# A change to a kernel

A Trainium2 kernel in raw Bass. Each change is traced through the code before it is run; then its result is given, and at the end why.

## The inputs

From the reference program:

~~~python
kernel_name = 'mk_xattn_ffn_d1_seqx_r4_f5fc03'
~~~

The reference program's inputs, by name, type and shape:

~~~text
x: float32 [8, 256, 512]
ctx_2048: float32 [8, 256, 512]
L0_xattn_Wi: float32 [1536, 16]
L0_xattn_bi: float32 [16]
L0_xattn_Wf: float32 [1536, 16]
L0_xattn_bf: float32 [16]
L0_xattn_ln_scale: float32 [512]
L0_ffn_gate_up_packed: int32 [2816, 64]
L0_ffn_gate_up_scales: float16 [4, 2816]
L0_ffn_down_packed: int32 [512, 176]
L0_ffn_down_scales: float16 [11, 512]
~~~

## The kernel

This version passes the check below. Parts that the changes do not touch are left out, as marked.

~~~python
from contextlib import ExitStack
import concourse.bass as bass
from concourse import mybir
F32 = mybir.dt.float32
F16 = mybir.dt.float16
I32 = mybir.dt.int32
ALU = mybir.AluOpType
ACT = mybir.ActivationFunctionType
AX = mybir.AxisListType
P = 128
B, S, E, NH = 8, 256, 512, 16
DH = E // NH
PAIRS = B // 2
TT = 2 * S // P
KT = E // P
HG = P // DH
I = 1408
FT = I // P
GU = 2 * FT
NW = E // 8
DW = I // 8
BLKS = 2
UNITS = 2 * KT
PX = 1024.0
EPS_LN = 1e-5
EPS = 1e-6
FP4_SCALE = 16384.0
SIGN_MASK = 0x80008000 - (1 << 32)
MAGN_MASK = 0x0E000E00
VAR_MAX = 1e38
RSQRT_START = float(0x5F3759DF)
GROWS = DH + NH
SCORES_AT = tuple(2 * u + 1 for u in range(UNITS))
SCORES = {h: u for u, h in enumerate(SCORES_AT)}
EXPS = {h - 2: u for u, h in enumerate(SCORES_AT) if u}
MASKS = {0: 0, **EXPS}
# ... lines 37 to 43 stand in the diff
PARTS = ((0, 1), (2,), (3,))
BEFORE_TURNS, BEFORE_BACK = 5, 5
GU_PREP = {0: range(5), 1: range(5, 7), 2: range(7, 9), 3: range(9, FT)}
DN_PREP = {6: range(4), 7: range(4, 8), 8: range(8, FT)}
DN_WORDS_AT = 2
class Chain:
    def __init__(self, eng, sem):
        self.eng, self.sem, self.per, self.n, self.base = eng, sem, None, 0, 0
    def start(self, p):
        if self.per is None and self.n:
            self.per = self.n
        self.base = 0 if self.per is None else p * self.per
# ... lines 56 to 64 left out
def xattn_ffn(nc, x, ctx, Wi, bi, Wf, bf, ln_scale, gu_packed, gu_scales, dn_packed, dn_scales, out):
# ... lines 66 to 68 left out
    negm_dram = nc.dram_tensor("negm_dram", (2 * NH, S), F32, kind="Internal").ap()
    es = ExitStack()
    with es:
        def sb(name, shape, dt=F32):
            return es.enter_context(nc.sbuf_tensor(name, shape, dt))
        def sem(name):
            return es.enter_context(nc.semaphore(name))
# ... lines 76 to 78 left out
        bias_col = sb("bias_col", [GROWS, 1])
        ln_row = sb("ln_row", [P, E])
        w_gate = sb("w_gate", [P, 3 * KT, GROWS])
        gu_val = sb("gu_val", [P, GU, KT, P], F16)
        w_down = sb("w_down", [P, FT, E])
        gu_scale = sb("gu_scale", [P, KT * GU])
        dn_scale = sb("dn_scale", [P, FT * KT])
        sc_raw = sb("sc_raw", [KT * GU, P], F16)
        dsc_raw = sb("dsc_raw", [FT * KT, P], F16)
        x_sb = sb("x_sb", [P, TT, E])
        x_res = sb("x_res", [P, TT, E])
        ctx_sb = sb("ctx_sb", [P, TT, E])
# ... lines 91 to 99 stand in the diff
        later = sb("later", [P, 2, HG, DH + 1])
        decay = sb("decay", [P, 2, NH])
        yT = sb("yT", [P, 2, KT, TT * P], F16)
        ffn = sb("ffn", [P, 8, TT * P])
        th = sb("th", [P, 2, TT * P])
        hT = sb("hT", [P, FT, TT * P])
        gates = negm[0:NH, 0].rearrange("q h s -> q (h s)").rearrange("q (g s) -> q g s", g=2)
        am = negm[0:NH, 1].rearrange("q h s -> q (h s)").rearrange("q (g s) -> q g s", g=2)
        lf = negm[0:NH, 2:4].rearrange("q u h s -> q (u h s)").rearrange("q (g s) -> q g s", g=4)
        nm = sb("nm", [NH, TT * P])
        aT = sb("aT", [P, 2, 2 * NH])
        floor = sb("floor", [P, 2, 2, NH])
# ... lines 112 to 116 left out
        vmean = sb("vmean", [P, 2, TT * NH])
        hn = sb("hn", [P, 4, TT * NH])
        hr = sb("hr", [P, TT * NH])
# ... lines 120 to 123 left out
            "p (o w) -> p o w", o=GU)
        dn_words = th[:].rearrange("p a b -> p (a b)").bitcast(I32)[:, 0:KT * DW].rearrange(
            "p (o w) -> p o w", o=KT)
        bits = yT[:].rearrange("p a b c -> p (a b c)").bitcast(I32)
        gu_bits = hT[:].rearrange("p a b -> p (a b)").bitcast(I32).rearrange(
            "p (o w i) -> p o w i", o=GU, i=4)
        gu_fp4 = hT[:].rearrange("p a b -> p (a b)").bitcast(F16).rearrange(
            "p (o k) -> p o k", o=GU)
        dn_bits = ffn[:].rearrange("p a b -> p (a b)").bitcast(I32)[:, 0:KT * 4 * DW].rearrange(
            "p (o w i) -> p o w i", o=KT, i=4)
        dn_fp4 = ffn[:].rearrange("p a b -> p (a b)").bitcast(F16)[:, 0:KT * I].rearrange(
            "p (o g w i h) -> p o i g w h", o=KT, g=FT, i=4, h=2)
# ... lines 136 to 142 stand in the diff
        po = es.enter_context(nc.psum_tensor("po", [P, 512], F32))
        pm = pq[:, 2]
        def spare(q, h):
            if isinstance(q, int) and q == PAIRS - 1:
                return h % 2 == 1
            return h == 0 or h % 2 == 1 and h >= SPARE
        def bank(q, h, g):
            if spare(q, h):
                return pq[:, g] if g < 3 else po[:]
            return pf[:, g]
        def bank_y(p, n):
            if isinstance(p, int) and p == 0:
                return pq[:, n % 2]
            return pq[:, 2] if n % 2 == 0 else po[:]
# ... lines 157 to 165 left out
        const_ready = sem("const_ready")
# ... lines 167 to 181 left out
        var1_ready = sem("var1_ready")
        rstd1_ready = sem("rstd1_ready")
        xn_ready = sem("xn_ready")
        vmean_ready = sem("vmean_ready")
        v_ready = sem("v_ready")
        xT_done = sem("xT_done")
        xT_read = sem("xT_read")
        g_done = sem("g_done")
        absf_ready = sem("absf_ready")
        softp_ready = sem("softp_ready")
        nm_ready = sem("nm_ready")
        am_ready = sem("am_ready")
# ... lines 194 to 200 stand in the diff
        state_ready = sem("state_ready")
        later_ready = sem("later_ready")
        o_whole = sem("o_whole")
        exp_done = sem("exp_done")
        mask_done = sem("mask_done")
        prod_done = sem("prod_done")
        pv_done = sem("pv_done")
        o_read = sem("o_read")
        osq_ready = sem("osq_ready")
        oscaled = sem("oscaled")
        hvar_ready = sem("hvar_ready")
        ols_ready = sem("ols_ready")
# ... lines 213 to 220 left out
        t_ready = sem("t_ready")
        tsum_ready = sem("tsum_ready")
        acc_ready = sem("acc_ready")
# ... lines 224 to 235 left out
        def _(sp):
            def load_ctx(p):
                if not (isinstance(p, int) and p == 0):
# ... lines 239 to 244 left out
            def load_xg(p, q):
                if q is not None:
                    sp.wait_ge(acc_ready, 4 * FT * q + 4 * FT)
                elif p > 0:
# ... lines 249 to 260 left out
            def spread_negm(p):
                sp.wait_ge(nm_ready, p + 1)
                take_wait(sp)
                if not (isinstance(p, int) and p == 0):
# ... lines 265 to 277 left out
            def load_units(units):
                for u in units:
                    hg, b = u // 2, u % 2
                    r = b * NH + hg * HG
                    sp.dma_start(negm[:, u % 4].rearrange("q h s -> q (h s)"),
                                 negm_dram[r:r + HG, :].rearrange("h s -> (h s)").partition_broadcast(P)
# ... lines 284 to 311 left out
            for i, w in enumerate((Wi, Wf)):
                sp.dma_start(w_gate[:, :, i * DH:i * DH + NH], w.rearrange("(k q) h -> q k h", q=P)
                             ).then_inc(s_const, 16)
            for i, v in enumerate((bi, bf)):
                sp.dma_start(bias_col[i * DH:i * DH + NH], v.rearrange("(h o) -> h o", o=1)
# ... lines 317 to 326 left out
                iteration(p, p - 1, p + 1)
            iteration(PAIRS - 1, PAIRS - 2, None)
            iteration(None, PAIRS - 1, None)
        @block.gpsimd
        def _(pool):
            def setup():
                pool.memset(ident[:], 0.0).then_inc(const_ready, 1)
                pool.wait_ge(const_ready, 1)
                pool.affine_select(out=ident[:], in_=ident[:], compare_op=ALU.not_equal, fill=1.0, base=0,
                                   pattern=[[-1, P]], channel_multiplier=1).then_inc(const_ready, 1)
                pool.wait_ge(const_ready, 2)
# ... lines 338 to 355 stand in the diff
            def centre_v(p):
                pool.wait_ge(vmean_ready, p + 1)
                pool.wait_ge(s_ctx, 16 * p + 16)
                if not (isinstance(p, int) and p == 0):
                    pool.wait_ge(pv_done, UNITS * p)
                for tt in range(TT):
                    m = vmean[:, 1, tt * NH:(tt + 1) * NH].unsqueeze(2).to_broadcast([P, NH, DH])
                    pool.tensor_tensor(v_sb[:, tt, :, 0:DH],
                                       ctx_sb[:, tt].rearrange("q (h d) -> q h d", d=DH), m, ALU.add
                                       ).then_inc(v_ready, 1)
# ... lines 366 to 383 stand in the diff
                for tt in range(TT):
                    pool.wait_ge(osq_ready, 2 * p + 1 + tt // 2)
                    o = tok[:, tt, :, 0:DH]
                    pool.tensor_tensor(o, o, ln_row[:].rearrange("q (h d) -> q h d", d=DH), ALU.mult
                                       ).then_inc(ols_ready, 1)
                pool.wait_ge(s_x, 16 * p + 16)
                for tt in range(TT):
                    pool.wait_ge(oscaled, TT * p + tt + 1)
                    xt = x_sb[:, tt].rearrange("q (h d) -> q h d", d=DH)
                    pool.tensor_tensor(xt, xt, tok[:, tt, :, 0:DH], ALU.add).then_inc(x1_ready, 1)
            def norm2(p):
                pool.wait_ge(var2_ready, p + 1)
                pool.tensor_tensor(rs[:, 1], vv[:, 1], neghalf[:, 0:TT], ALU.pow).then_inc(rstd2_ready, 1)
            def sum_t(q, h):
                pool.wait_ge(t_ready, 4 * FT * q + 2 * h + 2)
                t = ffn[:, 2 * (h % 2)]
                pool.tensor_tensor(t, t, ffn[:, 2 * (h % 2) + 1], ALU.add).then_inc(tsum_ready, 1)
            def gated(q, j):
                pool.wait_ge(acc_ready, 4 * FT * q + 4 * j + 4)
                pool.wait_ge(gg_ready, FT * q + j + 1)
                pool.tensor_tensor(hT[:, j], ffn[:, 6 + j % 2], th[:, j % 2], ALU.mult
                                   ).then_inc(h_ready, 1)
            def down(q, part):
                pool.wait_ge(ms_ready, 3 * q + part + 1)
                c = slice(PARTS[part][0], PARTS[part][-1] + 1)
# ... lines 409 to 441 left out
            centre_v(0)
            iteration(0, None, 1)
            for p in range(1, PAIRS - 1):
                iteration(p, p - 1, p + 1)
            iteration(PAIRS - 1, PAIRS - 2, None)
            iteration(None, PAIRS - 1, None)
        @block.scalar
        def _(act):
            chain = Chain(act, act_g)
            def read_xT(p, half):
                for m in range(half * KT, half * KT + KT):
# ... lines 453 to 460 stand in the diff
                chain.start(p)
                act.wait_ge(absf_ready, p + 1)
                chain.link(act.activation(lf[:, 1], lf[:, 0], ACT.Exp, scale=-1.0))
                act.activation(lf[:, 2], lf[:, 1], ACT.Ln, bias=1.0).then_inc(softp_ready, 1)
            def floors(p):
                act.wait_ge(aT_ready, p + 1)
                if not (isinstance(p, int) and p == 0):
                    act.wait_ge(hvar_ready, p)
                act.activation(floor[:].rearrange("q b c h -> q c b h"),
                               pm[:, 4 * NH:8 * NH].rearrange("q (c b h) -> q c b h", c=2, b=2),
                               ACT.Exp).then_inc(floor_ready, 1)
                act.activation(decay[:].rearrange("q b h -> q (b h)"), pm[:, 8 * NH:10 * NH], ACT.Exp
                               ).then_inc(floor_ready, 1)
            def exps(p, u):
                hg, b = u // 2, u % 2
                act.wait_ge(s_negm[u % 4], 32 * p + 16 * (u // 4) + 16)
                act.wait_ge(aT_ready, p + 1)
                if u >= 2:
                    act.wait_ge(pv_done, UNITS * p + u - 1)
                elif not (isinstance(p, int) and p == 0):
                    act.wait_ge(hvar_ready, p)
# ... lines 482 to 488 stand in the diff
                hg, b = u // 2, u % 2
                act.wait_ge(pv_done, UNITS * p + u + 1)
                act.activation(tok[:, 2 * b:2 * b + 2, hg * HG:(hg + 1) * HG, :].rearrange(
                                   "q c h d -> q c (h d)"),
                               po[:, 0:2 * HG * (DH + 1)].rearrange("q (c n) -> q c n", c=2),
                               ACT.Copy).then_inc(o_read, 1)
            def squares(p, b):
                act.wait_ge(o_whole, UNITS * p + UNITS - 1 + b)
                act.wait_ge(pv_done, UNITS * p + UNITS - 1 + b)
                g = slice(b * 2 * NH, (b + 1) * 2 * NH)
                act.activation(osq[:, g], tok[:].rearrange("q t h d -> q (t h) d")[:, g, 0:DH], ACT.Square
                               ).then_inc(osq_ready, 1)
            def read_yT(p):
                for n in range(KT):
                    act.wait_ge(yT_done, KT * p + n + 1)
                    if n == 0 and not (isinstance(p, int) and p == 0):
                        act.wait_ge(pu_done, 8 * FT * p)
                    act.activation(yT[:, 0, n], bank_y(p, n), ACT.Copy).then_inc(yh_ready, 1)
            def scale_t(q, h):
                o = h // 2 + h % 2 * FT
                if h >= 2:
                    act.wait_ge(acc_ready, 4 * FT * q + 2 * h - 3)
                for g in range(2):
                    act.wait_ge(pu_done, 8 * FT * q + 4 * h + g + 1)
                    act.activation(ffn[:, 2 * (h % 2) + g], bank(q, h, g), ACT.Copy,
                                   scale=gu_scale[:, g * GU + o:g * GU + o + 1]).then_inc(t_ready, 1)
            def tanh(q, j):
                act.wait_ge(acc_ready, 4 * FT * q + 4 * j + 2)
# ... lines 517 to 547 left out
            def iteration(p, q, n):
                for h in range(GU):
                    if q is not None:
                        scale_t(q, h)
                    elif h % 2 == 0 and h > 0:
# ... lines 553 to 591 left out
            iteration(0, None, 1)
            for p in range(1, PAIRS - 1):
                iteration(p, p - 1, p + 1)
            iteration(PAIRS - 1, PAIRS - 2, None)
            iteration(None, PAIRS - 1, None)
        @block.tensor
        def _(pe):
            def turn_x(p, half):
                first = isinstance(p, int) and p <= 1
                for m in range(half * KT, half * KT + KT):
                    n = TURNS[m]
# ... lines 603 to 609 stand in the diff
                    if m == KT:
                        pe.wait_ge(xn_ready, p + 1)
                    if m >= 2:
                        pe.wait_ge(xT_read, 2 * KT * p + m - 1)
                    for tt in range(TT):
                        c = slice((n % KT) * P, (n % KT + 1) * P)
                        src = xg[:, tt, c] if n < KT else ctx_sb[:, tt, c]
                        last = pe.transpose(pq[:, m % 2, tt * P:(tt + 1) * P], src, ident[:])
                    last.then_inc(xT_done, 1)
            def gate_sums(p):
                pe.wait_ge(xT_read, 2 * KT * (p + 1))
                if isinstance(p, int) and p == 0:
                    pe.wait_ge(wg_ready, 1)
                elif not (isinstance(p, int) and p == 1):
                    pe.wait_ge(yh_ready, KT * p)
                    pe.wait_ge(yl_ready, KT * p)
                for k in range(2 * KT):
                    last = pe.matmul(pm[0:GROWS, :], w_gate[:, k], xT[:, k],
                                     start=(k == 0), stop=(k == 2 * KT - 1))
                last.then_inc(g_done, 1)
            def turn_back(p):
                pe.wait_ge(am_ready, 2 * p + 2)
                take_wait(pe)
                for w in range(2):
                    for c in range(2):
                        for b in range(2):
                            k = (2 * (2 * w + c) + b) * NH
                            last = pe.transpose(pm[:, k:k + NH], am[:, w, b * S + c * P:b * S + (c + 1) * P],
                                                ident[0:NH, 0:NH])
                for b in range(2):
# ... lines 640 to 661 stand in the diff
                    pe.wait_ge(t_ready, 4 * FT * q + 2)
                pe.matmul(pq[:, 1, 0:HG * (DH + 1)], ctx_sb[:, 2 * b, hg * P:(hg + 1) * P],
                          vw[:, u % 2].rearrange("q h d -> q (h d)"), start=True, stop=True
                          ).then_inc(st_done, 1)
            def values(p, q, u):
                hg, b = u // 2, u % 2
                if u == 0 and q is not None:
                    pe.wait_ge(acc_ready, 4 * FT * q + 2)
                if u == 0:
                    pe.wait_ge(v_ready, TT * p + TT)
                if u > 0:
# ... lines 673 to 684 stand in the diff
                          ).then_inc(pv_done, 1)
            def turn_y(p):
                pe.wait_ge(yn_ready, p + 1)
# ... lines 688 to 694 stand in the diff
                    if n >= 2:
                        pe.wait_ge(yh_ready, KT * p + n - 1)
                        pe.wait_ge(yl_ready, KT * p + n - 1)
                    for tt in range(TT):
                        last = pe.transpose(bank_y(p, n)[:, tt * P:(tt + 1) * P],
                                            yn[:, tt, n * P:(n + 1) * P], ident[:])
                    last.then_inc(yT_done, 1)
            def ffn_up(q, h):
                if h == 0:
                    pe.wait_ge(yh_ready, KT * q + KT)
                    pe.wait_ge(yl_ready, KT * q + KT)
                prev = h - 1 if h and spare(q, h - 1) == spare(q, h) else h - 2
                if spare(q, h) and h == 0:
                    pe.wait_ge(xT_read, 2 * KT * (q + 2))
                    pe.wait_ge(floor_ready, 2 * (q + 2))
# ... lines 710 to 716 stand in the diff
                    if spare(q, h) and (prev < 0 or not spare(q, prev)):
                        pass
                    elif prev < 0 or spare(q, prev) != spare(q, h):
                        pe.wait_ge(o_ready, TT * q + g + 1)
                    elif g < 2:
                        pe.wait_ge(t_ready, 4 * FT * q + 2 * prev + 1 + g)
                    else:
                        pe.wait_ge(acc_ready, 4 * FT * q + 2 * prev - 1 + g)
                    for part in range(2):
                        last = pe.matmul(bank(q, h, g), gu_val[:, h // 2 + h % 2 * FT, g], yT[:, part, g],
                                         start=(part == 0), stop=(part == 1))
                    last.then_inc(pu_done, 1)
            def down(q, tt, js):
                if tt == 0 and js[0] == 0:
                    pe.wait_ge(t_ready, 4 * FT * (q + 1) - 2)
                if tt == 2 and js[0] == 0:
                    pe.wait_ge(acc_ready, 4 * FT * (q + 1) - 2)
                for j in js:
                    if tt == 0:
                        pe.wait_ge(h_ready, FT * q + j + 1)
                    last = pe.matmul(pf[:, tt], hT[:, j, tt * P:(tt + 1) * P], w_down[:, j],
                                     start=(j == 0), stop=(j == FT - 1))
                if js[-1] == FT - 1:
                    last.then_inc(dn_done, 1)
            def prepare(j):
                if j == 0:
                    pe.wait_ge(const_ready, 6)
# ... lines 744 to 747 left out
                for n in GU_PREP.get(j, ()):
# ... lines 749 to 753 left out
                    for o in range(2):
                        for g in range(KT):
                            k = (o * KT + g) * P
                            last = pe.transpose(
# ... lines 758 to 760 left out
                    last.then_inc(gut_done, 1)
                for n in DN_PREP.get(j, ()):
# ... lines 763 to 767 left out
                    for o in range(KT):
                        last = pe.transpose(
                            pf[:, n % 4, o * P:(o + 1) * P],
                            dn_f32[:, o, n * P:(n + 1) * P],
                            ident[:])
                    last.then_inc(dnt_done, 1)
            def iteration(p, q, n):
                for h in range(GU):
                    if q is not None:
                        ffn_up(q, h)
                    elif h % 2 == 0 and h > 0:
# ... lines 779 to 792 stand in the diff
                    down(q, 2, range(BEFORE_TURNS))
                if n is not None:
                    turn_x(n, 0)
                if p is not None and q is not None:
                    turn_y(p)
                if n is not None:
                    turn_x(n, 1)
                    gate_sums(n)
                if q is not None:
                    down(q, 2, range(BEFORE_TURNS, FT))
                    down(q, 3, range(BEFORE_BACK))
# ... lines 804 to 809 left out
            pe.wait_ge(const_ready, 6)
# ... lines 811 to 822 left out
        def _(dve):
# ... lines 824 to 835 left out
                    return
                g1.wait()
                dve.tensor_scalar(vv[:, 0], mv[:, 0, :, 1], EPS_LN, None, ALU.add).then_inc(var1_ready, 1)
            def norm1(p):
                dve.wait_ge(rstd1_ready, p + 1)
                for tt in range(TT):
                    last = dve.tensor_scalar(xg[:, tt], xg[:, tt], mv[:, 0, tt, 0:1], rs[:, 0, tt:tt + 1],
                                             ALU.subtract, ALU.mult)
                last.then_inc(xn_ready, 1)
            def v_means(p):
                dve.wait_ge(s_ctx, 16 * p + 16)
# ... lines 847 to 861 stand in the diff
                if isinstance(p, int) and p == 0:
                    dve.wait_ge(s_const, 16 * 7)
                f = slice(DH, DH + NH)
                g2.link(dve.tensor_scalar(gates[:, 1], pm[f, :], bias_col[f], None, ALU.add))
                dve.scalar_tensor_tensor(lf[:, 0], gates[:, 1], -1.0, gates[:, 1], ALU.mult, ALU.max
                                         ).then_inc(absf_ready, 1)
                g2.link(dve.tensor_scalar(gates[:, 0], pm[0:NH, :], bias_col[0:NH], None, ALU.add))
            def scans(p):
                dve.wait_ge(softp_ready, p + 1)
                g2.link(dve.scalar_tensor_tensor(lf[:, 3], gates[:, 1], 0.0, lf[:, 2], ALU.min, ALU.subtract))
                batches = slice(0, S), slice(S, 2 * S)
# ... lines 873 to 882 left out
                if not (isinstance(p, int) and p == 0):
                    dve.wait_ge(s_nm, 16 * p)
                dve.tensor_scalar(nm[:], lf[:, 2], -1.0, None, ALU.mult).then_inc(nm_ready, 1)
                dve.wait_ge(nm_ready, p + 1)
                for b in range(2):
                    c = slice(b * S + P, (b + 1) * S)
                    g2.inc(dve.tensor_scalar(lf[:, 0, c], nm[:, c], nm[:, b * S + P - 1:b * S + P], None,
                                             ALU.subtract))
                g2.wait()
                dve.scalar_tensor_tensor(am[:, 1], lf[:, 2], -1.0, lf[:, 1], ALU.mult, ALU.subtract
                                         ).then_inc(am_ready, 1)
# ... lines 894 to 907 stand in the diff
                dve.tensor_tensor(state[:, u % 2], pq[:, 1, 0:HG * (DH + 1)].rearrange(
                    "q (h d) -> q h d", h=HG), own_rows[:], ALU.mult).then_inc(state_ready, 1)
            def later_part(p, u):
                hg, b = u // 2, u % 2
                dve.wait_ge(pv_done, UNITS * p + u + 1)
                if u == 0:
                    dve.wait_ge(floor_ready, 2 * p + 2)
                dve.tensor_tensor(later[:, u % 2], pq[:, 1, HG * (DH + 1):2 * HG * (DH + 1)].rearrange(
                                      "q (h d) -> q h d", h=HG),
                                  decay[:, b, hg * HG:(hg + 1) * HG].unsqueeze(2).to_broadcast(
                                      [P, HG, DH + 1]), ALU.mult).then_inc(later_ready, 1)
            def add_later(p, u):
                hg, b = u // 2, u % 2
                dve.wait_ge(o_read, UNITS * p + u + 1)
                dve.wait_ge(later_ready, UNITS * p + u + 1)
                o = tok[:, 2 * b + 1, hg * HG:(hg + 1) * HG, :]
                dve.tensor_tensor(o, o, later[:, u % 2], ALU.add).then_inc(o_whole, 1)
            def post(p):
# ... lines 926 to 929 left out
                link(dve.scalar_tensor_tensor(hn[:, 0], sums[:, :, DH], -1.0, sums[:, :, DH],
                                              ALU.mult, ALU.max))
# ... lines 932 to 934 left out
                link(dve.tensor_tensor(hn[:, 2], hn[:, 1], hn[:, 1], ALU.mult))
                dve.wait_ge(osq_ready, 2 * p + 2)
                link(dve.tensor_reduce(hn[:, 0], osq, AX.X, ALU.add))
                link(dve.tensor_scalar(hn[:, 1], hn[:, 0], 1.0 / DH, None, ALU.mult))
                dve.scalar_tensor_tensor(hn[:, 3], hn[:, 2], EPS, hn[:, 1], ALU.mult, ALU.add
# ... lines 940 to 944 left out
                link(dve.tensor_scalar(hr[:].bitcast(I32), hn[:, 0].bitcast(I32), -1.0, RSQRT_START,
                                       ALU.mult, ALU.add))
                for _ in range(3):
                    link(dve.tensor_tensor(hn[:, 0], hr[:], hr[:], ALU.mult))
                    link(dve.scalar_tensor_tensor(hn[:, 1], hn[:, 0], -0.5, hn[:, 3], ALU.mult, ALU.mult))
                    link(dve.scalar_tensor_tensor(hr[:], hn[:, 1], 1.5, hr[:], ALU.add, ALU.mult))
                for tt in range(TT):
                    dve.wait_ge(ols_ready, TT * p + tt + 1)
                    o = tok[:, tt, :, 0:DH]
                    r = hr[:, tt * NH:(tt + 1) * NH].unsqueeze(2).to_broadcast([P, NH, DH])
                    dve.tensor_tensor(o, o, r, ALU.mult).then_inc(oscaled, 1)
# ... lines 956 to 961 left out
            def norm2(p):
                dve.wait_ge(rstd2_ready, p + 1)
                po_steps.link(dve.tensor_scalar(rk[:], rs[:, 1], PX, None, ALU.mult))
                for tt in range(TT):
                    last = dve.tensor_scalar(yn[:, tt].rearrange("q (w i h) -> q w h i", i=4, h=2),
                                             x_sb[:, tt].rearrange("q (w h i) -> q w h i", i=4, h=2),
                                             mv[:, 1, tt, 0:1], rk[:, tt:tt + 1], ALU.subtract, ALU.mult)
                last.then_inc(yn_ready, 1)
# ... lines 970 to 974 left out
            def ffn_up(q, h, p, u):
                j, w = h // 2, h % 2
                o = j + w * FT
                if u is not None:
                    products(p, u, (0,))
# ... lines 980 to 984 left out
                dve.scalar_tensor_tensor(acc, bank(q, h, 2), gu_scale[:, 2 * GU + o:2 * GU + o + 1],
                                         ffn[:, 2 * w], ALU.mult, ALU.add).then_inc(acc_ready, 1)
                dve.wait_ge(pu_done, 8 * FT * q + 4 * h + 4)
                dve.wait_ge(acc_ready, 4 * FT * q + 2 * h + 1)
                dve.scalar_tensor_tensor(acc, bank(q, h, 3), gu_scale[:, 3 * GU + o:3 * GU + o + 1],
                                         acc, ALU.mult, ALU.add).then_inc(acc_ready, 1)
                if u is not None:
                    products(p, u, (1,))
                    keep_state(p, u)
            def gate(q, j):
                dve.wait_ge(th_ready, FT * q + j + 1)
                dve.scalar_tensor_tensor(th[:, j % 2], th[:, j % 2], 1.0, ffn[:, 4 + j % 2],
                                         ALU.add, ALU.mult).then_inc(gg_ready, 1)
            def down(q, part):
                tiles = PARTS[part]
                c = slice(tiles[0], tiles[-1] + 1)
                dve.wait_ge(ss_ready, TT * q + tiles[-1] + 1)
                dve.tensor_scalar(ms[:, c], ssq[:, c], 1.0 / E, EPS, ALU.mult, ALU.add).then_inc(ms_ready, 1)
                dve.wait_ge(yr_ready, 3 * q + part + 1)
                dve.wait_ge(s_res, 16 * q + 16)
                for tt in tiles:
                    dve.scalar_tensor_tensor(x_res[:, tt], pf[:, tt], yr[:, tt:tt + 1], x_res[:, tt],
                                             ALU.mult, ALU.add).then_inc(o_ready, 1)
# ... lines 1008 to 1012 left out
            def decode(words, dst, a, bb, i):
                step(dve.tensor_scalar(a, words, 12 - 4 * i, SIGN_MASK, ALU.logical_shift_left,
                                       ALU.bitwise_and))
                if i < 3:
                    step(dve.tensor_scalar(bb, words, 9 - 4 * i, MAGN_MASK, ALU.logical_shift_left,
                                           ALU.bitwise_and))
                else:
                    step(dve.tensor_scalar(bb, words, 3, MAGN_MASK, ALU.logical_shift_right,
                                           ALU.bitwise_and))
                step(dve.tensor_tensor(dst(i), a, bb, ALU.bitwise_or))
                if i == 3:
# ... lines 1024 to 1030 stand in the diff
                dve.wait_ge(s_words, 32)
                o = slice(j * FT, (j + 1) * FT)
                a, bb = (bits[:, k * FT * NW:(k + 1) * FT * NW].rearrange("q (o w) -> q o w", o=FT)
                         for k in range(2))
                for i in range(4):
                    decode(gu_words[:, o], lambda i: gu_bits[:, o, :, i], a, bb, i)
            def prepare_down(j):
                if j < 4:
                    dve.wait_ge(xT_done, 2 * KT)
                    a, bb = (bits[:, k * KT * DW:(k + 1) * KT * DW].rearrange("q (o w) -> q o w", o=KT)
                             for k in range(2))
                    decode(dn_words, lambda i: dn_bits[:, :, :, i], a, bb, j)
# ... lines 1043 to 1047 left out
                for i in range(4):
                    s = dn_scale[:].rearrange("q (g o) -> q g o", o=KT)[:, :, o]
                    dve.tensor_tensor(
                        dn_f32[:, o].rearrange("q (g w h i) -> q i g w h", g=FT, h=2, i=4)[:, i],
                        dn_fp4[:, o, i], s.unsqueeze(2).unsqueeze(3).to_broadcast([P, FT, 16, 2]),
                        ALU.mult).then_inc(dn32_ready, 1)
            def iteration(p, q, n):
                for h in range(GU):
                    u = SCORES.get(h) if p is not None else None
                    if u is not None and q is None:
                        products(p, u, range(BLKS))
                        keep_state(p, u)
                    if q is not None:
                        if h % 2 == 0 and h > 0:
                            gate(q, h // 2 - 1)
                        ffn_up(q, h, p, u)
                    elif DN_WORDS_AT <= h < DN_WORDS_AT + 8:
                        prepare_down(h - DN_WORDS_AT)
                    if p is not None and h in VALUES:
# ... lines 1067 to 1074 stand in the diff
                        norm1(n)
                if q is None:
                    post(p)
                    v_means(n)
                    norm2_sums(p)
                    gate_rows(n)
                    norm2(p)
# ... lines 1082 to 1089 stand in the diff
                if p is not None:
                    post(p)
                if n is not None:
                    norm1_sums(n)
                if p is not None:
                    norm2_sums(p)
                if n is not None:
                    norm1(n)
                if p is not None:
                    norm2(p)
                    low_yT(p)
                if q is not None:
# ... lines 1102 to 1109 stand in the diff
                    down(q, 1)
                if n is not None:
                    read_a(n)
                if q is not None:
                    down(q, 2)
            norm1_sums(0)
            norm1(0)
            v_means(0)
# ... lines 1118 to 1126 stand in the diff
            dve.sem_inc(o_ready, TT)
            for p in range(1, PAIRS - 1):
                iteration(p, p - 1, p + 1)
            iteration(PAIRS - 1, PAIRS - 2, None)
            iteration(None, PAIRS - 1, None)
_INS = ["x", "ctx_2048", "L0_xattn_Wi", "L0_xattn_bi", "L0_xattn_Wf", "L0_xattn_bf", "L0_xattn_ln_scale",
        "L0_ffn_gate_up_packed", "L0_ffn_gate_up_scales", "L0_ffn_down_packed", "L0_ffn_down_scales"]
def kernel(**inputs):
    import numpy as _np
    import concourse.bacc as _bacc
    from concourse import mybir as _mybir
    from concourse.bass_utils import run_bass_kernel_spmd as _run
# ... lines 1139 to 1144 left out
    args.append(nc.dram_tensor("out_0", (B, S, E), F32, kind="ExternalOutput").ap())
# ... lines 1146 to 1148 left out
~~~

## The check

Each version is built for the chip and then run in the instruction-level simulator with its race detector on. The run must end, and the outputs must be finite and agree with the reference within bounds. A version can fail by a data race, a semaphore race, a deadlock, NaN or inf, wrong values, a read of memory that it has not written, or a refusal by the build. The simulator fills memory that was never written with NaN and refuses most reads of bytes that still belong to an earlier tile.

## Change 1, to the kernel above

~~~diff
--- before.py
+++ after.py
@@ -37,7 +37,6 @@
 VALUES = {h + 1: u for u, h in enumerate(SCORES_AT)}
 READ_O = {h + 2: u for u, h in enumerate(SCORES_AT)}
 ADD = {h + 2: u for u, h in enumerate(SCORES_AT)}
-SPREAD = {SCORES_AT[1] + 3: 2, SCORES_AT[3] + 3: 3}
 SQUARES = {SCORES_AT[-2] + 3: 0, SCORES_AT[-1] + 3: 1}
 SPARE = 19
 TURNS = (*range(KT, 2 * KT), *range(KT))
@@ -91,9 +90,8 @@
         tok = sb("tok", [P, TT, NH, DH + 1])
         xT = sb("xT", [P, 2 * KT, TT * P])
         v_sb = sb("v_sb", [P, TT, NH, DH + 1])
-        q_diag = sb("q_diag", [P, 2, HG, TT * P])
         negm = sb("negm", [P, 4, HG, S])
-        dmat = sb("dmat", [P, 2, BLKS, HG, P])
+        dmat = sb("dmat", [P, 2, 2, BLKS, HG // 2, P])
         vw = sb("vw", [P, 2, HG, DH + 1])
         state = sb("state", [P, 2, HG, DH + 1])
         own_rows = sb("own_rows", [P, HG, DH + 1])
@@ -136,7 +134,7 @@
         dn_f32 = hT[:].rearrange("p a b -> p (a b)").rearrange("p (o k) -> p o k", o=KT)
         xg = ffn[:, 0:TT]
         yn = tok[:].rearrange("p a b c -> p a (b c)")[:, :, 0:E]
-        osq = dmat[:].rearrange("p a b c d -> p (a b c d)")[:, 0:TT * E].rearrange(
+        osq = dmat[:].rearrange("p a r b c d -> p (a r b c d)")[:, 0:TT * E].rearrange(
             "p (g d) -> p g d", d=DH)
         pf = es.enter_context(nc.psum_tensor("pf", [P, 4, 512], F32))
         pq = es.enter_context(nc.psum_tensor("pq", [P, 3, 512], F32))
@@ -194,7 +192,6 @@
         back_done = sem("back_done")
         aT_ready = sem("aT_ready")
         floor_ready = sem("floor_ready")
-        qdiag_ready = sem("qdiag_ready")
         qk_done = sem("qk_done")
         vw_ready = sem("vw_ready")
         st_done = sem("st_done")
@@ -338,18 +335,17 @@
                 pool.tensor_copy(ident16[:], ident[:]).then_inc(const_ready, 1)
                 pool.memset(neghalf[:], -0.5).then_inc(const_ready, 1)
                 pool.memset(v_sb[:, :, :, DH:DH + 1], 1.0).then_inc(const_ready, 1)
-                pool.memset(q_diag[:], 0.0).then_inc(const_ready, 1)
                 pool.memset(w_gate[:, :, NH:DH], 0.0).then_inc(const_ready, 1)
                 pool.memset(own_rows[:], float(DH) ** -0.5).then_inc(const_ready, 1)
-                pool.wait_ge(const_ready, 8)
+                pool.wait_ge(const_ready, 7)
                 pool.affine_select(out=own_rows[:], in_=own_rows[:], compare_op=ALU.is_ge, fill=0.0, base=0,
                                    pattern=[[-DH, HG], [0, DH + 1]], channel_multiplier=1
                                    ).then_inc(const_ready, 1)
-                pool.wait_ge(const_ready, 9)
+                pool.wait_ge(const_ready, 8)
                 pool.affine_select(out=own_rows[:], in_=own_rows[:], compare_op=ALU.is_ge, fill=0.0,
                                    base=DH - 1, pattern=[[DH, HG], [0, DH + 1]], channel_multiplier=-1
                                    ).then_inc(const_ready, 1)
-                pool.wait_ge(const_ready, 10)
+                pool.wait_ge(const_ready, 9)
             def rstd1(p):
                 pool.wait_ge(var1_ready, p + 1)
                 pool.tensor_tensor(rs[:, 0], vv[:, 0], neghalf[:, 0:TT], ALU.pow).then_inc(rstd1_ready, 1)
@@ -366,18 +362,20 @@
             def mask(p, u):
                 pool.wait_ge(exp_done, UNITS * p + u + 1)
                 take_wait(pool)
-                for blk in range(BLKS):
-                    d = dmat[:, u % 2, blk]
+                for half in range(2):
+                    d = dmat[:, u % 2, half].rearrange("q k h s -> q (k h) s")
                     pool.affine_select(out=d, in_=d, compare_op=ALU.is_ge, fill=0.0, base=0,
                                        pattern=[[0, HG], [1, P]], channel_multiplier=-1
                                        ).then_inc(mask_done, 1)
                 hg, b = u // 2, u % 2
                 if u == 0:
                     pool.wait_ge(v_ready, TT * p + TT)
-                pool.wait_ge(mask_done, 2 * UNITS * p + 2 * u + 1)
-                pool.tensor_tensor(vw[:, u % 2], v_sb[:, 2 * b, hg * HG:(hg + 1) * HG, :],
-                                   dmat[:, u % 2, 0, :, P - 1:P].to_broadcast([P, HG, DH + 1]), ALU.mult
-                                   ).then_inc(vw_ready, 1)
+                for half in range(2):
+                    pool.wait_ge(mask_done, 2 * UNITS * p + 2 * u + 1 + half)
+                    pool.tensor_tensor(vw[:, u % 2, 2 * half:2 * half + 2],
+                                       v_sb[:, 2 * b, hg * HG + 2 * half:hg * HG + 2 * half + 2, :],
+                                       dmat[:, u % 2, half, 0, :, P - 1:P].to_broadcast([P, 2, DH + 1]), ALU.mult
+                                       ).then_inc(vw_ready, 1)
             def post(p):
                 if isinstance(p, int) and p == 0:
                     pool.wait_ge(s_const, 16 * 7)
@@ -453,8 +451,7 @@
                     n = TURNS[m]
                     act.wait_ge(xT_done, 2 * KT * p + m + 1)
                     if m == 0 and not (isinstance(p, int) and p == 0):
-                        act.wait_ge(qdiag_ready, NH * p)
-                        act.wait_ge(qk_done, BLKS * UNITS * p)
+                        act.wait_ge(qk_done, UNITS * p)
                         act.wait_ge(pv_done, UNITS * p)
                     act.activation(xT[:, n], pq[:, m % 2], ACT.Copy).then_inc(xT_read, 1)
             def softplus(p):
@@ -482,7 +479,7 @@
                 for h in range(HG):
                     bh = b * NH + hg * HG + h
                     for c in range(BLKS):
-                        last = act.activation(dmat[:, u % 2, c, h], negm[:, u % 4, h, c * P:(c + 1) * P],
+                        last = act.activation(dmat[:, u % 2, h // 2, c, h % 2], negm[:, u % 4, h, c * P:(c + 1) * P],
                                               ACT.Exp, bias=aT[:, c, bh:bh + 1])
                 last.then_inc(exp_done, 1)
             def read_o(p, u):
@@ -603,7 +600,7 @@
                     if m == 0:
                         pe.wait_ge(s_ctx, 16 * p + 16)
                         if not (isinstance(p, int) and p == 0):
-                            pe.wait_ge(prod_done, BLKS * UNITS * p)
+                            pe.wait_ge(prod_done, 2 * UNITS * p)
                             pe.wait_ge(later_ready, UNITS * p)
                         if not first:
                             pe.wait_ge(t_ready, 4 * FT * (p - 1))
@@ -640,22 +637,29 @@
                     last = pe.transpose(pm[:, (8 + b) * NH:(9 + b) * NH], lf[:, 0, b * S + P:(b + 1) * S],
                                         ident[0:NH, 0:NH])
                 last.then_inc(back_done, 1)
-            def scores(p, q, u):
+            def scores(p, q, u, hh):
                 hg, b = u // 2, u % 2
-                pe.wait_ge(qdiag_ready, NH * p + HG * (hg + 1))
-                if u == 0:
+                if u == 0 and hh == 0:
                     pe.wait_ge(floor_ready, 2 * p + 2)
+                if hh == 0:
+                    pe.wait_ge(xT_read, 2 * KT * p + KT + hg + 1)
+                    if u > 0:
+                        pe.wait_ge(prod_done, 2 * UNITS * p + 2 * u)
+                    elif q is not None:
+                        pe.wait_ge(t_ready, 4 * FT * q + 1)
+                        pe.wait_ge(acc_ready, 4 * FT * q + 1)
                 for blk in range(BLKS):
-                    if u > 0:
-                        pe.wait_ge(prod_done, BLKS * UNITS * p + BLKS * (u - 1) + blk + 1)
-                    elif q is not None:
-                        pe.wait_ge(*((t_ready, 4 * FT * q + 1), (acc_ready, 4 * FT * q + 1))[blk])
                     t0 = b * S + blk * P
-                    pe.matmul(pq[:, 2 * blk], xT[:, KT + hg, t0:t0 + P],
-                              q_diag[:, hg % 2, :, t0:t0 + P], start=True, stop=True).then_inc(qk_done, 1)
+                    for half in range(2):
+                        r = slice((2 * half + hh) * DH, (2 * half + hh + 1) * DH)
+                        c = (blk * 2 + hh) * P
+                        last = pe.matmul(pq[:, 2 * half, c:c + P], xT[r, KT + hg, t0:t0 + P],
+                                         xT[r, hg, t0:t0 + P], start=True, stop=True)
+                if hh == 1:
+                    last.then_inc(qk_done, 1)
             def state_sums(p, q, u):
                 hg, b = u // 2, u % 2
-                pe.wait_ge(vw_ready, UNITS * p + u + 1)
+                pe.wait_ge(vw_ready, 2 * UNITS * p + 2 * u + 2)
                 if u > 0:
                     pe.wait_ge(later_ready, UNITS * p + u)
                 elif q is not None:
@@ -673,12 +677,14 @@
                     pe.wait_ge(o_read, UNITS * p + u)
                 elif not (isinstance(p, int) and p == 0):
                     pe.wait_ge(o_read, UNITS * p)
-                for s in range(2):
-                    pe.wait_ge(prod_done, BLKS * UNITS * p + BLKS * u + 1 + s)
-                    for h in range(HG):
-                        pe.matmul(po[:, (s * HG + h) * (DH + 1):(s * HG + h + 1) * (DH + 1)],
-                                  dmat[:, u % 2, s, h], v_sb[:, 2 * b + s, hg * HG + h],
-                                  start=True, stop=True)
+                for half in range(2):
+                    pe.wait_ge(prod_done, 2 * UNITS * p + 2 * u + 1 + half)
+                    for s in range(BLKS):
+                        for hh in range(2):
+                            h = 2 * half + hh
+                            pe.matmul(po[:, (s * HG + h) * (DH + 1):(s * HG + h + 1) * (DH + 1)],
+                                      dmat[:, u % 2, half, s, hh], v_sb[:, 2 * b + s, hg * HG + h],
+                                      start=True, stop=True)
                 pe.wait_ge(state_ready, UNITS * p + u + 1)
                 pe.matmul(pq[:, 1, HG * (DH + 1):2 * HG * (DH + 1)], xT[:, hg, b * S + P:(b + 1) * S],
                           state[:, u % 2].rearrange("q h d -> q (h d)"), start=True, stop=True
@@ -688,7 +694,7 @@
                 if isinstance(p, int) and p == 0:
                     pe.wait_ge(xT_read, 2 * KT * 2)
                 else:
-                    pe.wait_ge(prod_done, BLKS * UNITS * (p + 1))
+                    pe.wait_ge(prod_done, 2 * UNITS * (p + 1))
                     pe.wait_ge(o_read, UNITS * (p + 1))
                     pe.wait_ge(acc_ready, 4 * FT * p)
                 for n in range(KT):
@@ -710,7 +716,7 @@
                     pe.wait_ge(o_read, UNITS * (q + 1))
                 elif spare(q, h) and (prev < 0 or not spare(q, prev)):
                     pairs = PAIRS if isinstance(q, int) and q == PAIRS - 1 else q + 2
-                    pe.wait_ge(prod_done, BLKS * UNITS * pairs)
+                    pe.wait_ge(prod_done, 2 * UNITS * pairs)
                     pe.wait_ge(later_ready, UNITS * pairs)
                     pe.wait_ge(o_read, UNITS * pairs)
                 for g in range(KT):
@@ -779,14 +785,16 @@
                         prepare(h // 2)
                     if p is not None:
                         if q is None and h in VALUES and VALUES[h] + 1 < UNITS:
-                            scores(p, q, VALUES[h] + 1)
+                            scores(p, q, VALUES[h] + 1, 0)
                         if h in VALUES:
                             values(p, q, VALUES[h])
                             if q is None and VALUES[h] + 1 < UNITS:
+                                scores(p, q, VALUES[h] + 1, 1)
                                 state_sums(p, q, VALUES[h] + 1)
                         if h in SCORES and (q is not None or SCORES[h] == 0):
-                            scores(p, q, SCORES[h])
+                            scores(p, q, SCORES[h], 0)
                             state_sums(p, q, SCORES[h])
+                            scores(p, q, SCORES[h], 1)
                 if q is not None:
                     down(q, 0, range(FT))
                     down(q, 1, range(FT))
@@ -847,15 +855,6 @@
                 g1.link(dve.tensor_reduce(vmean[:, 0], ctx_sb[:].rearrange("q t (h d) -> q (t h) d", d=DH),
                                        AX.X, ALU.add))
                 dve.tensor_scalar(vmean[:, 1], vmean[:, 0], -1.0 / DH, None, ALU.mult).then_inc(vmean_ready, 1)
-            def spread_q(p, hg):
-                dve.wait_ge(xT_read, 2 * KT * p + KT + hg + 1)
-                if isinstance(p, int) and p == 0 and hg == 0:
-                    dve.wait_ge(const_ready, 10)
-                if hg >= 2:
-                    dve.wait_ge(qk_done, BLKS * (UNITS * p + 2 * (hg - 1)))
-                for h in range(HG):
-                    r = slice(h * DH, (h + 1) * DH)
-                    dve.tensor_copy(q_diag[r, hg % 2, h], xT[r, hg]).then_inc(qdiag_ready, 1)
             def gate_rows(p):
                 g2.start(p)
                 dve.wait_ge(g_done, p + 1)
@@ -894,14 +893,14 @@
             def read_a(p):
                 dve.wait_ge(back_done, p + 1)
                 dve.tensor_copy(aT[:].rearrange("q c n -> q (c n)"), pm[:, 0:4 * NH]).then_inc(aT_ready, 1)
-            def products(p, u, blks):
-                for blk in blks:
-                    if blk == 0:
+            def products(p, u, halves):
+                for half in halves:
+                    if half == 0:
                         dve.wait_ge(mask_done, 2 * UNITS * p + 2 * u + 2)
-                        dve.wait_ge(vw_ready, UNITS * p + u + 1)
-                    dve.wait_ge(qk_done, BLKS * UNITS * p + BLKS * u + blk + 1)
-                    d = dmat[:, u % 2, blk].rearrange("q h s -> q (h s)")
-                    dve.scalar_tensor_tensor(d, pq[:, 2 * blk], float(DH) ** -0.5, d, ALU.mult, ALU.mult
+                        dve.wait_ge(vw_ready, 2 * UNITS * p + 2 * u + 2)
+                        dve.wait_ge(qk_done, UNITS * p + u + 1)
+                    d = dmat[:, u % 2, half].rearrange("q k h s -> q (k h s)")
+                    dve.scalar_tensor_tensor(d, pq[:, 2 * half], float(DH) ** -0.5, d, ALU.mult, ALU.mult
                                              ).then_inc(prod_done, 1)
             def keep_state(p, u):
                 dve.wait_ge(st_done, UNITS * p + u + 1)
@@ -1024,7 +1023,7 @@
                     dve.sem_inc(fp4_ready, 1)
             def gate_weights():
                 dve.wait_ge(s_const, 16 * 7)
-                dve.wait_ge(const_ready, 10)
+                dve.wait_ge(const_ready, 9)
                 dve.tensor_tensor(w_gate[:, KT:2 * KT], w_gate[:, KT:2 * KT], w_gate[:, 2 * KT:3 * KT],
                                   ALU.add).then_inc(wg_ready, 1)
             def prepare_up(j):
@@ -1067,8 +1066,6 @@
                         later_part(p, VALUES[h])
                     if p is not None and h in ADD:
                         add_later(p, ADD[h])
-                    if p is not None and h in SPREAD:
-                        spread_q(p, SPREAD[h])
                     if q is None and 11 <= h < 11 + TT:
                         norm1_sums(n, (h - 11,))
                     if q is None and h == 11 + TT:
@@ -1082,8 +1079,6 @@
                     scans(n)
                     low_yT(p)
                     read_a(n)
-                    spread_q(n, 0)
-                    spread_q(n, 1)
                     return
                 if q is not None:
                     gate(q, FT - 1)
@@ -1102,8 +1097,6 @@
                     down(q, 0)
                 if n is not None:
                     v_means(n)
-                    spread_q(n, 0)
-                    spread_q(n, 1)
                     gate_rows(n)
                     scans(n)
                 if q is not None:
@@ -1118,9 +1111,7 @@
             gate_weights()
             prepare_up(0)
             gate_rows(0)
-            spread_q(0, 0)
             scans(0)
-            spread_q(0, 1)
             read_a(0)
             prepare_up(1)
             iteration(0, None, 1)
~~~

### Trace

1. Hunks in order.
- `SPREAD`, `q_diag`, `qdiag_ready` removed.
- `dmat` becomes [P, 2, half, BLKS, 2, P]; the `osq` view follows, 2048 elements as before.
- Pool `setup`: one memset fewer; `const_ready` waits 7, 8, 9.
- `mask`: selects per half; two `vw` products, `vw_ready` twice per unit.
- ACT `read_xT`: drops `qdiag_ready`, `qk_done` at `UNITS * p`.
- `exps`: new `dmat` index.
- `turn_x`, `turn_y`, `ffn_up`: `BLKS` written as 2.
- `scores(p, q, u, hh)`: 32-row matmuls from `xT` into `pq[:, 0]` and `pq[:, 2]`; one `qk_done` per unit.
- `state_sums`: `vw_ready` doubled. `values`: loop reordered.
- PE `iteration`: hh 0 and hh 1 issued apart.
- `spread_q` and its calls removed; `products` per half; `gate_weights` waits 9.

2. `const_ready`. Increments now: ident memset 1, ident select 2, `ident16` 3, `neghalf` 4, `v_sb` ones 5, `w_gate` 6, `own_rows` memset 7, selects 8, 9. Waits 7, 8, 9 each equal everything issued so far. The unchanged `pe.wait_ge(const_ready, 6)` now names the `w_gate` memset, which precedes the wait for 7 as `q_diag` preceded the wait for 8, and still covers `ident`. `gate_weights` waits 9, the total, and comes before `keep_state` reads `own_rows` on the DVE. Left-out lines may hold other `const_ready` waits.

3. Indices. Head h = 2·half + hh. `exps` writes `dmat[u%2, h//2, c, h%2]`, so a half is laid out (blk, hh, s). `scores` writes column `(blk*2 + hh)*P` of `pq[:, 2*half]`: blk 0 gives 0 and 128, blk 1 gives 256 and 384, the same order `products` flattens. Rows r: hh 0 gives 0:32 and 64:96; hh 1 gives 32:64 and 96:128, that is heads 0, 2 and 1, 3. Both operands use the same r, output [128, 128] from partition 0. The select pattern `[[0, HG], [1, P]]` spans (k h) = 4 entries. `vw` half takes blk 0, last column, heads 2·half..2·half+1, shape [P, 2, 33]. `values` reads `dmat[half, s, hh]` into column (s·4 + h)·33. All agree.

4. Counts. `qk_done`: 8 per pair; `products` waits 8p+u+1 (p=0: 1 … 8; p=3, u=7: 32); `read_xT` waits 8p. `vw_ready`: 16 per pair; both waiters want 16p+2u+2 (2 at u=0, 64 at the last). `mask_done`, `prod_done`: 16 per pair, unchanged. No wait exceeds its total.

5. Waits lost with `spread_q`. `xT_read >= 8p + KT + hg + 1` moves into `scores` at hh 0. `TURNS[m]` is 4..7 for m 0..3 and 0..3 for m 4..7, so count 5+hg covers `xT[:, hg]` and all of `xT[:, 4:8]`. The `qk_done` wait guarded only `q_diag`. Overwriting `xT` in `read_xT(p)` waits `qk_done` 8p, attached to the last hh 1 matmul; the Trainium skill, "TensorE: Matmul & The Clock Gate", states that matmuls start and end in program order, so earlier ones are done. This closes.

6. Banks 0 and 2 against other engines. For u > 0, hh 0 waits `prod_done` 16p+2u, both halves of unit u−1. For u = 0 with q: `t_ready` 44q+1 frees `pq[:, 0]` after `scale_t` g=0, `acc_ready` 44q+1 frees `pq[:, 2]`, `floor_ready` frees `pm`. hh 1 follows hh 0 on the PE, and `products(u)` reads nothing until `qk_done`. In `ffn_up`, later spare use waits `prod_done` 16·pairs. Ordered.

7. Deadlock, first pair (q None). At h=1: scores(0,0), state_sums(0), scores(0,1). `state_sums` waits `vw_ready` 2, which depends on `mask`, `exp_done`, `v_ready`, not on `qk_done`. At h=2: scores(1,0) waits `prod_done` 2 from `products(0)`, which needs `qk_done` 1, already issued. values(0) needs `state_ready` 1, from `keep_state(0)`. state_sums(1) needs `later_ready` 1, after `pv_done` 1. With q, h=3: scores(1,0) waits `prod_done` 16p+2, from DVE `ffn_up` h=1; state_sums(1) waits `later_ready` from DVE h=2, which precedes `products(p,1,(0,))` at h=3. No cycle appears.

8. Zero regions. Each score matmul has `start=True, stop=True` and disjoint columns; clearing written-bits leaves the data, and nothing accumulates. Values survive.

9. Row tiles sharing a bank. The Trainium skill, "PSUM — Partial Sum Buffer", states that different row tiles cannot access one bank at once, that software must synchronise them, and that two such writes into one bank and quadrant raise a collision. Within one call: hh 0 issues rows 0→bank 0, 64→bank 2, 0→bank 0, 64→bank 2; each bank sees one row tile. Across calls: hh 1 writes bank 0 from row tile 32 and bank 2 from row tile 96, all four quadrants, with no `products` between. Does anything order rows 0→bank 0 (hh 0) against rows 32→bank 0 (hh 1)?

10. Between them stand `state_sums` (q given, or u=0) or `values` (q None). The hh 0 matmuls increment nothing: `last.then_inc(qk_done, 1)` runs only `if hh == 1`. The waits between are `vw_ready`, `later_ready`, `t_ready`, `o_read`, `prod_done` of unit u−1, `state_ready`; none of them follows completion of the hh 0 matmuls of this unit. What separates them is queue order plus a full 128-row matmul (`ctx_sb` × `vw`, or `dmat` × `v_sb`). Step 5's ordering fixes start order and end order; it does not say that a later matmul starts only after an earlier one has ended, and tiles in different row groups are described as overlapping. The Trainium skill does not say that an intervening full-array matmul serves as the required synchronisation. So the pair is without a semaphore on every unit, first at p=0, u=0.

11. A second cross-tile pair: hh 1 of unit u−1 against hh 0 of unit u. Here `prod_done` 16p+2u follows `products`, which waited `qk_done`; closed by semaphore.

12. Legality. Start partitions 0, 32, 64, 96 are listed tile positions, and fp32 operands in SBUF match earlier use. The same TensorE page remarks that quadrant 3 has a hardware fault in its bus table, which concerns column groups; the operand at partition 96 is a row tile. A refusal there remains possible but is not shown. SBUF shrinks by 16 KiB per partition.

13. Weighing. Counts, indices and cross-engine waits close. The one open item is step 10: writes from row tiles 0 and 32 into bank 0, and 64 and 96 into bank 2, with no completion wait between. It occurs on every schedule, at the first unit. If the intervening full-row matmul counts as ordering, the version passes; otherwise a PSUM bank conflict is reported first. The forecast is the bank conflict, with a pass close behind and a refusal at partition 96 third.

Verdict before the run: it fails with a data race (chance of passing: 42 in 100).

### Result

The version failed with a data race.

~~~text
PsumBankConflict: PSUM bank conflict (core 0): PE WRITE(pq) and the earlier PE WRITE(pq) both use PSUM bank 4, partitions 0-31, and nothing orders them: the earlier instruction is PE instruction #95 and engine PE is only synchronized with PE instructions through #92. PSUM collision: two Tensor Engine matmuls from different row tiles (stationary operands at SBUF partitions 0 and 32, tiling mode 32x128) write the same PSUM bank quadrant (partitions 0-127 and 0-127) without ordering. The PE array runs different row tiles of one tiling mode concurrently; on trn2 this is NRT error 1004 (PSUM_COLLISION) at 4 or more fp32 columns per matmul and silently wrong sums at 1-2 columns.
Prior Instruction I-2309 :  PE Matmult out=[dt.float32@pq_set+256:[[1536, 128], [1, 128]]] in=[dt.float32@xT_set+128:[[4096, 32], [1, 128]], dt.float32@xT_set+2176:[[4096, 32], [1, 128]]] start_tensor_calc=True stop_tensor_calc=True tile_size=(32, 128) tile_position=(0, 0) 
Current Instruction I-2313 :  PE Matmult out=[dt.float32@pq_set+128:[[1536, 128], [1, 128]]] in=[dt.float32@xT_set+131072:[[4096, 32], [1, 128]], dt.float32@xT_set+133120:[[4096, 32], [1, 128]]] start_tensor_calc=True stop_tensor_calc=True tile_size=(32, 128) tile_position=(32, 0) 
Prior Instruction Traceback:
  File
~~~

## Trying a fix

Steps 9 and 10 found it. PE #95, I-2309, is the hh 0 write from row tile 0 at pq+256; I-2313 is the hh 1 write from row tile 32 at pq+128, the same bank. PE is synchronized only through #92, because none of the waits between follows completion of the hh 0 matmuls.

~~~diff
--- before.py
+++ after.py
@@ -452,5 +452,5 @@
                     act.wait_ge(xT_done, 2 * KT * p + m + 1)
                     if m == 0 and not (isinstance(p, int) and p == 0):
-                        act.wait_ge(qk_done, UNITS * p)
+                        act.wait_ge(qk_done, 2 * UNITS * p)
                         act.wait_ge(pv_done, UNITS * p)
                     act.activation(xT[:, n], pq[:, m % 2], ACT.Copy).then_inc(xT_read, 1)
@@ -649,4 +649,6 @@
                         pe.wait_ge(t_ready, 4 * FT * q + 1)
                         pe.wait_ge(acc_ready, 4 * FT * q + 1)
+                else:
+                    pe.wait_ge(qk_done, 2 * UNITS * p + 2 * u + 1)
                 for blk in range(BLKS):
                     t0 = b * S + blk * P
@@ -656,6 +658,5 @@
                         last = pe.matmul(pq[:, 2 * half, c:c + P], xT[r, KT + hg, t0:t0 + P],
                                          xT[r, hg, t0:t0 + P], start=True, stop=True)
-                if hh == 1:
-                    last.then_inc(qk_done, 1)
+                last.then_inc(qk_done, 1)
             def state_sums(p, q, u):
                 hg, b = u // 2, u % 2
@@ -899,5 +900,5 @@
                         dve.wait_ge(mask_done, 2 * UNITS * p + 2 * u + 2)
                         dve.wait_ge(vw_ready, 2 * UNITS * p + 2 * u + 2)
-                        dve.wait_ge(qk_done, UNITS * p + u + 1)
+                        dve.wait_ge(qk_done, 2 * UNITS * p + 2 * u + 2)
                     d = dmat[:, u % 2, half].rearrange("q k h s -> q (k h s)")
                     dve.scalar_tensor_tensor(d, pq[:, 2 * half], float(DH) ** -0.5, d, ALU.mult, ALU.mult
~~~

The last hh 0 matmul now raises `qk_done`, and hh 1 waits for that count, 16p + 2u + 1, which covers banks 0 and 2 because matmuls end in order. Readers wait for 16p + 2u + 2 and 16p; 64 is the total. The hh 0 group needs nothing from hh 1 of its unit, so no cycle arises. A second fault hidden behind the first conflict is the main remaining risk, and a small one. Chance of passing: 87 in 100.

The patched version passed the check.

The pass confirms that one completion wait per unit, with the doubled `qk_done` counts, orders the two row-tile groups; the patched version was not run on a chip. It cures the fault and keeps the 32-row matmuls.

## Why change 1 failed

The rule comes from the Trainium skill, "PSUM — Partial Sum Buffer": matmuls from different row tiles may not write one PSUM bank quadrant at the same time, and software must synchronise them.

The passing kernel had no such pair: `q_diag` let each score matmul use all 128 rows.

Overlap of such writes gives error 1004 on a chip; whether the full-row matmul between them prevents that overlap was not tested on a chip.

The trace in hindsight. The deciding steps were 9 and 10.

Step 10's list of the waits between is incomplete: for q None and u = 1, `values` of unit 0 also waits on `v_ready`. That wait does not follow the hh 0 matmuls either, so "without a semaphore on every unit" holds, and the printed lines of `scores`, `state_sums` and `values` show it. Step 2 also left unseen `const_ready` waits open; the pass shows no fault there.

The first result settles that the checker does not count the intervening 128-row matmul as ordering. The patched version keeps rows 96:128, so the build accepts partition 96, which step 12 had left open. Step 13 rated a pass too close.

To carry over. When full-height matmuls are replaced by matmuls on row slices, list for each PSUM bank and quadrant which row tiles write it. Writes from two different row tiles of one tiling mode into one bank and quadrant need, between them, either an explicit drain or an increment on the earlier matmul, or on one that ends after it, and a wait for it before the later one, either directly or through another engine; queue order, even with another matmul between, does not satisfy the check.
